# A change to a kernel

A Trainium2 kernel in raw Bass. Each change is traced through the code before it is run; then its result is given, and at the end why.

## The inputs

From the reference program:

~~~python
kernel_name = 'mk_perceiver_d1_seqx_r8_c4ef7a'
~~~

The reference program's inputs, by name, type and shape:

~~~text
x: float32 [32, 64, 128]
ctx_1024: float32 [32, 128, 128]
mask_SxS2_ik0: int32 [64, 128]
L0_xattn_Wq: float32 [128, 128]
L0_xattn_bq: float32 [128]
L0_xattn_Wk: float32 [128, 128]
L0_xattn_bk: float32 [128]
L0_xattn_Wv: float32 [128, 128]
L0_xattn_bv: float32 [128]
L0_xattn_Wo: float32 [128, 128]
L0_xattn_bo: float32 [128]
L0_attn_A: float32 [32]
L0_attn_Wb: float32 [128, 32]
L0_attn_bb: float32 [32]
L0_attn_Wc: float32 [32, 128]
L0_attn_bc: float32 [128]
L0_attn_Wd: float32 [128, 128]
L0_attn_bd: float32 [128]
L0_attn_Wdelta: float32 [128, 32]
L0_attn_bdelta: float32 [32]
L0_ffn_routers: float32 [4, 128, 16]
L0_ffn_W1: float32 [16, 128, 512]
L0_ffn_W2: float32 [16, 512, 128]
~~~

## The kernel

This version passes the check below. Parts that the changes do not touch are left out, as marked.

~~~python
from contextlib import ExitStack
import concourse.bass as bass
from concourse import mybir
P = 128
F32 = mybir.dt.float32
BF16 = mybir.dt.bfloat16
I32 = mybir.dt.int32
ACT = mybir.ActivationFunctionType
ALU = mybir.AluOpType
AX = mybir.AxisListType.X
EPS = 1e-5
MASKED = -1e30
HEADS = 16
def ds(start, size):
    return bass.ds(start, size)
def perceiver_block(nc, x, ctx, mask, Wq, bq, Wk, bk, Wv, bv, Wo, bo, A, Wb, bb, Wc, bc, Wd, bd,
                    Wdelta, bdelta, routers, W1, W2, out):
    B, S, D = x.shape
    T = ctx.shape[1]
    HD = D // HEADS
    H = A.shape[0]
    L, _, E = routers.shape
    FF = W1.shape[2]
    N = B * S
    NT = N // P
    BT = P // S
    NG = P // H
    GT = NT // NG
    GW = GT * P
    PIECES = NT + E - 1
    PC = 32
    FC = FF // P
    FIRST = 4
    PAIRS = HEADS // 2
    NV = 5
# ... lines 36 to 39 left out
    rows = [nc.dram_tensor(f"token_rows_{i}", (N, D), F32, kind="Internal").ap() for i in range(2)]
    def col(v):
        return v.rearrange("(n a) -> n a", a=1)
    with ExitStack() as stack:
        def sb(name, shape, dt=F32):
            return stack.enter_context(nc.sbuf_tensor(name, shape, dt))
        def sem(name):
            return stack.enter_context(nc.semaphore(name))
        banks = [stack.enter_context(nc.psum_tensor(f"bank{i}", [P, 512], F32)) for i in range(8)]
        wq, wk, wv, wo, wd = (sb(n, [P, D]) for n in ("wq", "wk", "wv", "wo", "wd"))
# ... lines 50 to 59 left out
        ident = sb("ident", [P, P])
# ... lines 61 to 67 left out
        keep_any = sb("keep_any", [P, 1])
        head_of = sb("head_of", [P, HEADS])
        own_head = sb("own_head", [P, 4])
        head_ones = sb("head_ones", [P, 4, 32])
# ... lines 72 to 86 left out
        xln = sb("xln", [P, 2, D])
        cx = sb("cx", [P, 2, BT, D])
        aT = sb("aT", [P, 2, 3 * P])
# ... lines 90 to 93 left out
        vm = sb("vm", [P, 3, BT * 4, 160])
        nmax = sb("nmax", [P, 4, 4])
        pp = sb("pp", [P, 4, 512])
        ppT = sb("ppT", [P, 4, 512])
        rden = sb("rden", [P, P])
        attnT = sb("attnT", [P, 2, P])
# ... lines 100 to 142 left out
        OF_FOUR = 16 * NT // 4
# ... lines 144 to 152 left out
        W_ATT = 16 * len(attention_weights)
        W_LATER = 16 * len(later_weights)
        def each_tile(body):
            for t in range(NT):
                body(t, t % 2, first=t == 0, last=t == NT - 1)
        def layers(eng, body):
            with eng.Fori(0, L // 2) as two:
                for parity in range(2):
                    body(two * 2 + parity, parity, two)
        def piece_steps(step):
            for i in range(PIECES + 2):
                step(i)
        def entry(table, piece, engine, most):
            return nc.values_load(
                table[0:1, piece:piece + 1], engines=[engine], min_val=0, max_val=most,
                skip_runtime_bounds_check_because="the vector engine computes it within these bounds")
        def wait_alone(eng, which, value):
            eng.wait_ge(which, value)
            eng.sem_inc(s["waited_alone"], 1)
        def wait_normalised(eng, nth, q):
            eng.wait_ge(s["ln_even"] if q % 2 == 0 else s["ln_odd"], 2 * nth + (q // 2 + 1))
        block = stack.enter_context(nc.Block())
        @block.sync
        def _(sp):
            sp.dma_start(xs[:, 0:FIRST, :], x_t[:, 0:FIRST, :]).then_inc(s["x_first_loaded"], 16)
            def load_ctx(t, u, first, last):
                if t >= 2:
                    wait_alone(sp, s["tr_done"], t - 1)
                sp.dma_start(cx[:, u, :, :], ctx_t[:, ds(t * BT, BT), :]).then_inc(ctx_loaded[u], 16)
            load_ctx(0, 0, True, False)
            for dst, src in attention_weights:
# ... lines 184 to 200 left out
            def load_next(layer, source):
                wait_alone(sp, s["t_done"], (layer + 2) * 4)
                for u in range(4):
                    wait_alone(sp, scattered[u], (layer + 1) * OF_FOUR)
                for q in range(4):
                    sp.dma_start(cur[:, 4 * q:4 * q + 4, :],
                                 source[q * 4 * P:(q + 1) * 4 * P, :].rearrange("(t p) d -> p t d", p=P)) \
                        .then_inc(cur_loaded[q], 16)
# ... lines 209 to 217 left out
        def _(pool):
# ... lines 219 to 257 left out
            def queries(t, u):
                pool.wait_ge(s["qk_evac"], t + 1)
                if t >= 2:
                    for r in range(4):
                        pool.wait_ge(scored[r], t - 1)
                for b in range(BT):
                    last = g.tensor_tensor(
                        qm[:, u, b, :, :], qT[:, u, b * S:(b + 1) * S].unsqueeze(1).broadcast_to([P, 4, S]),
                        own_head[:].unsqueeze(2).broadcast_to([P, 4, S]), ALU.mult)
                last.then_inc(s["qm_ready"], 1)
            def tile_of(t):
                return xs[:, ds(t, 1), :].rearrange("p a d -> p (a d)")
            def xln_tile(t, u):
                if t >= 2:
                    pool.wait_ge(s["tr_done"], t - 1)
                g.tensor_scalar(xln[:, u, :], tile_of(t), mean[:, ds(t, 1)], rstd[:, ds(t, 1)],
                                ALU.subtract, ALU.mult).then_inc(s["xln_ready"], 1)
            def add_out_bias(t):
                pool.wait_ge(s["xln_ready"], t + 1)
                g.tensor_tensor(tile_of(t), tile_of(t), bor[:], ALU.add).then_inc(s["xo_ready"], 1)
            def pool_tile(t, u, first, last):
                if t + 2 < NT:
                    queries(t + 2, u)
                if t + 4 < NT:
                    xln_tile(t + 4, u)
                    add_out_bias(t + 4)
# ... lines 284 to 303 left out
            def one_layer(layer, parity, two):
                src, dst = rows[parity], rows[1 - parity]
                wait_alone(pool, s["tiles_hot"], layer + 1)
                for n in range(2, NV):
                    last = g.tensor_tensor(carried[:, :, n, :], oht[:],
                                           vals[:, :, n:n + 1].broadcast_to([P, NT, NT]), ALU.mult)
                last.then_inc(s["carried_ready"], 1)
                wait_alone(pool, s["tokens_ready"], layer + 1)
# ... lines 312 to 328 left out
        def _(act):
            a = nc.scalar
            def std_of(n, tiles):
                act.wait_ge(s["stats_ready"], n)
                a.activation(rstd[:, tiles], rstd[:, tiles], ACT.Sqrt).then_inc(s["sqrt_ready"], 1)
            def normalise_odd_quarters(nth):
                act.wait_ge(s["offset_ready"], nth + 1)
                for q in (1, 3):
                    for t in range(4 * q, 4 * q + 4):
                        last = a.activation(cur[:, t, :], xs[:, t, :], ACT.Identity, bias=offset[:, t:t + 1],
                                            scale=rstd[:, t:t + 1])
                    last.then_inc(s["ln_odd"], 1)
            step = [0]
            std_of(1, slice(0, FIRST))
            act.wait_ge(s["w_loaded"], W_ATT)
            a.mul(bqc[:], bqc[:], float(HD) ** -0.5).then_inc(s["act_step"], 1)
            step[0] += 1
            act.wait_ge(s["act_step"], step[0])
            def evac_inputs(t, u):
                act.wait_ge(s["tr_done"], t + 1)
                if t >= 2:
                    act.wait_ge(s["v_done"], t - 1)
                a.copy(aT[:, u, :], banks[4][:, 0:3 * P]).then_inc(s["a_evac"], 1)
            def evac_qk(t, u):
                act.wait_ge(s["qk_done"], t + 1)
                if t >= 2:
                    act.wait_ge(s["qm_ready"], t - 1)
                    for r in range(4):
                        act.wait_ge(scored[r], t - 1)
                a.activation(qT[:, u, :], banks[7][:, 0:P], ACT.Identity, bias=bqc[:, 0:1],
                             scale=float(HD) ** -0.5)
                a.activation(kT[:, u, :], banks[7][:, P:3 * P], ACT.Identity, bias=bkc[:, 0:1],
                             scale=1.0).then_inc(s["qk_evac"], 1)
            def exp_scores(t, r, first):
                n = 4 * t + r
                act.wait_ge(s["nmax_ready"], n + 1)
                if not first:
                    act.wait_ge(s["pt_done"], n - 3)
                for k in range(4):
                    last = a.activation(pp[:, r, k * T:(k + 1) * T], banks[r][:, k * T:(k + 1) * T],
                                        ACT.Exp, bias=nmax[:, r, k:k + 1], scale=1.0)
                last.then_inc(s["exp_done"], 1)
            def evac_pt3(t):
                act.wait_ge(s["pt_done"], 4 * t + 4)
                if t >= 1:
                    act.wait_ge(s["od_done"], t)
                a.copy(ppT[:, 3, :], banks[4][:, :]).then_inc(s["pt_evac_act"], 1)
            def tile(t, u, first, last):
                if t + 1 < NT and not first:
                    evac_qk(t + 1, 1 - u)
                if t + 2 < NT and not first:
                    evac_inputs(t + 2, u)
                if not first:
                    evac_pt3(t - 1)
                for r in range(4):
                    exp_scores(t, r, first)
            evac_inputs(0, 0)
            evac_qk(0, 0)
            evac_inputs(1, 1)
            evac_qk(1, 1)
            evac_inputs(2, 0)
            std_of(2, slice(FIRST, NT))
            each_tile(tile)
            evac_pt3(NT - 1)
            def evac_tiles():
                for q in (1, 3):
                    act.wait_ge(s["t_done"], q + 1)
                    a.copy(curT[:, q * 512:(q + 1) * 512], banks[q][:, :]).then_inc(s["t_evac"], 1)
            std_of(3, slice(0, NT))
            normalise_odd_quarters(0)
            evac_tiles()
            act.wait_ge(s["later_loaded"], W_LATER)
            a.activation(a_tmp[:, 0:1], a4[:], ACT.Abs).then_inc(s["act_step"], 1)
            step[0] += 1
            act.wait_ge(s["act_step"], step[0])
            a.activation(a_tmp[:, 1:2], a_tmp[:, 0:1], ACT.Exp, scale=-1.0)
            act.wait_ge(s["scan_mm"], 1)
            a.activation(sC[:], banks[4][:, :], ACT.Abs, bias=bdl4[:, 0:1]).then_inc(s["scan_abs"], 1)
            act.wait_ge(s["scan_abs"], 1)
            a.activation(sC[:], sC[:], ACT.Exp, scale=-1.0).then_inc(s["act_step"], 1)
            step[0] += 1
            act.wait_ge(s["act_step"], step[0])
            a.activation(sC[:], sC[:], ACT.Ln, bias=1.0)
            a.activation(a_tmp[:, 2:3], a_tmp[:, 1:2], ACT.Ln, bias=1.0).then_inc(s["scan_soft"], 1)
            act.wait_ge(s["scan_cum"], 1)
            a.activation(decay[:, :, 1:S + 1], sD[:].rearrange("p (b t) -> p b t", t=S), ACT.Exp,
                         scale=-1.0).then_inc(s["scan_exp"], 1)
            act.wait_ge(s["scan_b"], 1)
            a.activation(sA[:], sD[:], ACT.Exp).then_inc(s["scan_exp"], 1)
            std_of(4, slice(0, NT))
            normalise_odd_quarters(1)
            def one_layer(layer, parity, two):
                done = layer * 4 + 4
                for q in (0, 2):
                    act.wait_ge(s["t_done"], done + (q + 1))
                    a.copy(curT[:, q * 512:(q + 1) * 512], banks[q][:, :]).then_inc(s["t_evac"], 1)
                act.wait_ge(s["sh_ready"], layer + 1)
                a.activation(ex[:], ex[:], ACT.Exp).then_inc(s["ex_ready"], 1)
                wait_alone(act, s["pieces_ready"], layer + 1)
                def step(i):
                    if i < PIECES:
                        e = entry(piece_expert, i, mybir.EngineType.Activation, E - 1)
                        if i >= 2:
                            act.wait_ge(s["h_mm"], layer * PIECES + (i - 1))
                        a.copy(w1_piece[:, i % 2, :], w1[:, ds(e * FF, FF)]).then_inc(s["w1_staged"], 1)
                    if i < NT:
                        act.wait_ge(s["xT_mm"], layer * NT + (i + 1))
                        a.copy(xT[:, i * P:(i + 1) * P], banks[i % 2][:, 0:P]).then_inc(s["xT_evac"], 1)
                    if 0 <= i - 1 < PIECES:
                        j = i - 1
                        act.wait_ge(s["h_mm"], layer * PIECES + (j + 1))
                        if j >= 2:
                            act.wait_ge(s["h_ready"], layer * PIECES + (j - 1))
                        a.activation(th[:, j % 2, :], banks[2 + j % 2][:, :], ACT.Tanh, scale=0.5) \
                            .then_inc(s["tanh_done"], 1)
                piece_steps(step)
            layers(act, one_layer)
        @block.tensor
        def _(pe):
            mm = nc.tensor.matmul
            pe.wait_ge(s["consts_pool"], 4)
            def transposes_in(t, u):
                pe.wait_ge(s["xln_ready"], t + 1)
                pe.wait_ge(ctx_loaded[u], (t - u) * 8 + 16)
                if t < 3:
                    if t >= 1:
                        pe.wait_ge(s["a_evac"], t)
                else:
                    pe.wait_ge(s["pt_evac_dve"], 3 * (t - 3) + 1)
                nc.tensor.transpose(banks[4][:, 0:P], xln[:, u, :], ident[:])
                nc.tensor.transpose(banks[4][:, P:2 * P], cx[:, u, 0, :], ident[:])
                nc.tensor.transpose(banks[4][:, 2 * P:3 * P], cx[:, u, 1, :], ident[:]) \
                    .then_inc(s["tr_done"], 1)
            def project_qk(t, u):
                pe.wait_ge(s["a_evac"], t + 1)
                if t >= 1:
                    pe.wait_ge(s["qk_evac"], t)
                mm(banks[7][:, 0:P], wq[:], aT[:, u, 0:P], start=True, stop=True)
                mm(banks[7][:, P:3 * P], wk[:], aT[:, u, P:3 * P], start=True, stop=True) \
                    .then_inc(s["qk_done"], 1)
            def project_v(t, u):
                if t >= 2:
                    pe.wait_ge(s["pt_evac_dve"], 3 * (t - 1))
                elif t == 1:
                    pe.wait_ge(s["v_evac"], 1)
                for b in range(BT):
                    last = mm(banks[5][:, b * D:(b + 1) * D], aT[:, u, (1 + b) * P:(2 + b) * P], wv[:],
                              start=True, stop=True)
                last.then_inc(s["v_done"], 1)
            def scores(t, u, first):
                pe.wait_ge(s["qm_ready"], t + 1)
                pe.wait_ge(s["qk_evac"], t + 1)
                if not first:
                    pe.wait_ge(s["exp_done"], 4 * t)
                for r in range(4):
                    half = slice((r % 2) * S, (r % 2 + 1) * S)
                    mm(banks[r][:, :].rearrange("p (k t) -> p k t", k=4), pair_rows[half, :],
                       mask_bias[half, :].unsqueeze(1).broadcast_to([S, 4, T]), start=True, stop=False)
                for k in range(4):
                    b, pair = k // 2, k % 2
                    for r in range(4):
                        rows_of = slice(32 * r, 32 * r + 32)
                        last = mm(banks[r][:, k * T:(k + 1) * T],
                                  qm[rows_of, u, b, 2 * pair:2 * pair + 2, :].rearrange("p j s -> p (j s)"),
                                  kT[rows_of, u, b * T:(b + 1) * T], start=False, stop=(k == 3))
                        if k == 3:
                            last.then_inc(scored[r], 1)
            def transpose_probs(t, r):
                pe.wait_ge(s["exp_done"], 4 * t + r + 1)
                if r == 3:
                    pe.wait_ge(s["a_evac"], NT if t + 3 >= NT else t + 4)
                elif r == 0 and (t >= 1):
                    pe.wait_ge(s["pt_evac_act"], t)
                elif r == 1:
                    pe.wait_ge(s["v_evac"], NT if t + 1 >= NT else t + 2)
                elif r == 2:
                    pe.wait_ge(s["pt_evac_dve"], 3 * t + 2)
                bank = banks[4] if r in (0, 3) else banks[5]
                for k in range(4):
                    last = nc.tensor.transpose(bank[:, k * P:(k + 1) * P], pp[:, r, k * P:(k + 1) * P],
                                               ident[:])
                last.then_inc(s["pt_done"], 1)
            def values(t, u):
                pe.wait_ge(s["pt_evac_dve"], 3 * t + 3)
                pe.wait_ge(s["pt_evac_act"], t + 1)
                pe.wait_ge(s["v_evac"], t + 1)
                if t >= 1:
                    pe.wait_ge(s["x_updated"], t)
                for which in range(2):
                    for b in range(BT):
                        for j in range(4):
                            at = (2 * b + j // 2) * P + (j % 2) * S
                            for r in range(4):
                                lhsT = vm[:, t % 3, b * 4 + r, 32 * j:32 * j + 32] if which == 0 else head_ones[:, j, :]
                                c = which * P + b * S
                                last = mm(banks[6][32 * r:32 * r + 32, c:c + S], lhsT, ppT[:, r, at:at + S],
                                          start=(which == 0 and b == 0 and j == 0),
                                          stop=(which == 1 and b == 1 and j == 3))
                last.then_inc(s["od_done"], 1)
            def project_out(t, u):
                pe.wait_ge(s["attn_ready"], t + 1)
                mm(banks[6][:, 2 * P:3 * P], attnT[:, u, :], wo[:], start=True, stop=True) \
                    .then_inc(s["wo_done"], 1)
            def tile(t, u, first, last):
                scores(t, u, first)
                if not first:
                    transpose_probs(t - 1, 3)
                if not last:
                    project_v(t + 1, 1 - u)
                if t + 2 < NT:
                    project_qk(t + 2, u)
                if not first:
                    values(t - 1, 1 - u)
                transpose_probs(t, 0)
                transpose_probs(t, 1)
                if t + 3 < NT:
                    transposes_in(t + 3, 1 - u)
                if not first:
                    project_out(t - 1, 1 - u)
                transpose_probs(t, 2)
            transposes_in(0, 0)
            transposes_in(1, 1)
            pe.wait_ge(s["w_loaded"], W_ATT)
            project_v(0, 0)
            project_qk(0, 0)
            project_qk(1, 1)
            transposes_in(2, 0)
            pe.wait_ge(s["consts_dve"], 2)
            each_tile(tile)
            transpose_probs(NT - 1, 3)
            values(NT - 1, 1)
            project_out(NT - 1, 1)
            def stay_warm(bank, products):
                for n in range(products):
                    mm(bank[:, :].rearrange("p (k t) -> p k t", k=4), onesb[:],
                       trib[:].unsqueeze(1).broadcast_to([P, 4, P]), start=True, stop=True)
            def transpose_tiles(wait_for_quarter):
                for q in range(4):
                    wait_for_quarter(q)
                    for k in range(4):
                        last = nc.tensor.transpose(banks[q][:, k * P:(k + 1) * P], cur[:, 4 * q + k, :],
                                                   ident[:])
                    last.then_inc(s["t_done"], 1)
            stay_warm(banks[7], 14)
            transpose_tiles(lambda q: wait_normalised(pe, 0, q))
            pe.wait_ge(s["t_evac"], 4)
            pe.wait_ge(s["later_loaded"], W_LATER)
            for w, bank in ((wdl, banks[4]), (wb, banks[5])):
                for g in range(NG):
                    last = mm(bank[H * g:H * (g + 1), :], w[:], curT[:, g * GW:(g + 1) * GW],
                              start=True, stop=True)
                last.then_inc(s["scan_mm"], 1)
            for k in range(NT):
                mm(banks[k // 4][:, (k % 4) * P:(k % 4 + 1) * P], curT[:, k * P:(k + 1) * P], wd[:],
                   start=(k % 4 == 0), stop=False)
            stay_warm(banks[7], 14)
            pe.wait_ge(s["scan_h"], 1)
            for k in range(NT):
                g, c = k // GT, k % GT
                last = mm(banks[k // 4][:, (k % 4) * P:(k % 4 + 1) * P], sC[:, c * P:(c + 1) * P],
                          wc_own[:, g, :], start=False, stop=(k % 4 == 3))
                if k % 4 == 3:
                    last.then_inc(s["scan_out"], 1)
            stay_warm(banks[7], 24)
            pe.wait_ge(s["w1_loaded"], 16)
            pe.wait_ge(s["w2_loaded"], 16)
            pe.wait_ge(s["x2_ready"], 4)
            def one_layer(layer, parity, two):
# ... lines 597 to 599 left out
                for g in range(4):
                    last = mm(banks[4][32 * g:32 * g + 32, :], rnow[:], curT[:, g * 512:(g + 1) * 512],
                              start=True, stop=True)
                last.then_inc(s["logits_done"], 1)
                pe.wait_ge(s["lgT_ready"], layer + 1)
                for c in range(4):
                    last = nc.tensor.transpose(banks[5][:, c * P:(c + 1) * P], lgT[:, c * P:(c + 1) * P],
                                               ident[:])
                last.then_inc(s["lg_done"], 1)
                stay_warm(banks[7], 10)
                pe.wait_ge(s["oh_ready"], layer + 1)
                def blocks(a, b):
                    return banks[6][:, a * E:b * E]
                for k in range(NT):
                    last = mm(blocks(k + 1, NT + 1).rearrange("p (k e) -> p k e", e=E), onesb[:],
                              ohb[:, k * E:(k + 1) * E].unsqueeze(1).broadcast_to([P, NT - k, E]),
                              start=(k == 0), stop=(k == NT - 1))
                    if k == 0:
                        mm(blocks(0, 1), trib[:], ohb[:, 0:E], start=False, stop=False)
                        mm(blocks(1, NT), trib[:], ohb[:, E:], start=False, stop=False)
                last.then_inc(s["rank_mm"], 1)
                stay_warm(banks[7], 16)
                pe.wait_ge(s["carried_ready"], layer + 1)
                for k in range(NT):
                    if k % (NT // 2) == 0:
                        pe.wait_ge(s["inv_in"], layer * 2 + (k // (NT // 2) + 1))
                    last = mm(banks[4][:, 0:NV * NT], ohr[:, k, :],
                              carried[:, k, :, :].rearrange("p v j -> p (v j)"),
                              start=(k == 0), stop=(k == NT - 1))
                last.then_inc(s["inv_done"], 1)
                stay_warm(banks[7], 10)
                wait_alone(pe, s["pieces_ready"], layer + 1)
                def count(j):
                    return layer * PIECES + j
                tile_of = [entry(piece_tile, 0, mybir.EngineType.PE, NT - 1)]
                def step(i):
                    if i < NT:
                        pe.wait_ge(gathered[i % 4], layer * OF_FOUR + (i // 4 + 1) * 16)
                        if i >= 2:
                            pe.wait_ge(s["xT_evac"], layer * NT + (i - 1))
                        nc.tensor.transpose(banks[i % 2][:, 0:P], xin[:, i % 4, :], ident[:]) \
                            .then_inc(s["xT_mm"], 1)
                    if 0 <= i - 1 < PIECES:
# ... lines 643 to 655 left out
                    if 0 <= i - 2 < PIECES:
# ... lines 657 to 661 left out
                        for c in range(FC):
                            last = mm(banks[6 + j % 2][:, 0:D], hh[:, j % 2, c * P:(c + 1) * P],
                                      w2[:, ds(e * FF + c * P, P)], start=(c == 0), stop=(c == FC - 1))
                        last.then_inc(s["y_mm"], 1)
                piece_steps(step)
                stay_warm(banks[5], 28)
            layers(pe, one_layer)
        @block.vector
        def _(dve):
            v = nc.vector
            step = [0]
            def link(ins):
                ins.then_inc(s["dve_step"], 1)
                step[0] += 1
                dve.wait_ge(s["dve_step"], step[0])
            def tile_stats(t):
                return v.bn_stats(st[:, ds(t, 1), :].rearrange("p a k -> p (a k)"),
                                  xs[:, ds(t, 1), :].rearrange("p a d -> p (a d)")).then_inc(s["x_stats"], 1)
            def finish_stats(n, done, tiles):
                dve.wait_ge(s["x_stats"], done)
                m, gap, r = mean[:, tiles], half_gap[:, tiles], rstd[:, tiles]
                v.tensor_tensor(m, st[:, tiles, 1], st[:, tiles, 4], ALU.add)
                v.tensor_tensor(gap, st[:, tiles, 1], st[:, tiles, 4], ALU.subtract)
                link(v.tensor_tensor(r, st[:, tiles, 2], st[:, tiles, 5], ALU.add))
                v.tensor_scalar(m, m, 0.5, None, ALU.mult)
                v.tensor_tensor(gap, gap, gap, ALU.mult)
                link(v.tensor_scalar(r, r, 1.0 / D, EPS, ALU.mult, ALU.add))
                v.scalar_tensor_tensor(r, gap, 0.25, r, ALU.mult, ALU.add).then_inc(s["stats_ready"], 1)
            def invert_std(n, tiles):
                dve.wait_ge(s["sqrt_ready"], n)
                v.reciprocal(rstd[:, tiles], rstd[:, tiles]).then_inc(s["rstd_ready"], 1)
                dve.wait_ge(s["rstd_ready"], n)
            def normalise_even_quarters():
                v.scalar_tensor_tensor(offset[:], mean[:], -1.0, rstd[:], ALU.mult, ALU.mult) \
                    .then_inc(s["offset_ready"], 1)
                for q in (0, 2):
                    for t in range(4 * q, 4 * q + 4):
                        last = normalise(cur[:, t, :], t)
                    last.then_inc(s["ln_even"], 1)
            def normalise(out, t):
                return v.tensor_scalar(out, xs[:, ds(t, 1), :].rearrange("p a d -> p (a d)"),
                                       mean[:, ds(t, 1)],
                                       rstd[:, ds(t, 1)], ALU.subtract, ALU.mult)
            dve.wait_ge(s["x_first_loaded"], 16)
            for t in range(FIRST):
                tile_stats(t)
            finish_stats(1, FIRST, slice(0, FIRST))
            def make_masks():
                dve.wait_ge(s["consts_pool"], 4)
                v.tensor_reduce(out=own_head[:], in_=head_of[:].rearrange("p (g j) -> p j g", j=4), axis=AX,
                                op=ALU.add).then_inc(s["consts_dve"], 1)
                dve.wait_ge(s["w_loaded"], W_ATT)
                for b in range(BT):
                    v.tensor_copy(bvr2[:, b * D:(b + 1) * D], bvr[:])
                v.tensor_scalar(mask_bias[:], mask_i[:], 0.0, MASKED, ALU.is_equal, ALU.mult)
                link(v.tensor_scalar(keep[:], mask_i[:], 0.0, None, ALU.not_equal))
                v.tensor_reduce(out=keep_any[:], in_=keep[:], axis=AX, op=ALU.max).then_inc(s["consts_dve"], 1)
            def values_evac(t, u):
                dve.wait_ge(s["v_done"], t + 1)
                if t >= 3:
                    dve.wait_ge(s["od_done"], t - 2)
                v.tensor_tensor(vm[:, t % 3, :, :].rearrange("p n (j x) -> p n j x", x=40)[:, :, :, 0:HD],
                                banks[5][:, 0:BT * D].rearrange("p (n j d) -> p n j d", j=4, d=HD),
                                bvr2[:].rearrange("p (n j d) -> p n j d", j=4, d=HD), ALU.add) \
                    .then_inc(s["v_evac"], 1)
            def scores_max(t, r, first):
                dve.wait_ge(scored[r], t + 1)
                if not first:
                    dve.wait_ge(s["exp_done"], 4 * (t - 1) + r + 1)
                v.tensor_reduce(out=nmax[:, r, :], in_=banks[r][:, :].rearrange("p (k t) -> p k t", k=4),
                                axis=AX, op=ALU.max, negate=True).then_inc(s["nmax_ready"], 1)
            def evac_pt(t, r):
                dve.wait_ge(s["pt_done"], 4 * t + r + 1)
                if t >= 1:
                    dve.wait_ge(s["od_done"], t)
                v.tensor_copy(ppT[:, r, :], banks[4 + r % 2 if r < 2 else 5][:, :]).then_inc(s["pt_evac_dve"], 1)
            def attention_out(t, u):
                dve.wait_ge(s["od_done"], t + 1)
                if t >= 2:
                    dve.wait_ge(s["wo_done"], t - 1)
                v.reciprocal(rden[:], banks[6][:, P:2 * P]).then_inc(s["rden_ready"], 1)
                dve.wait_ge(s["rden_ready"], t + 1)
                v.tensor_tensor(attnT[:, u, :], banks[6][:, 0:P], rden[:], ALU.mult).then_inc(s["attn_ready"], 1)
            def residual(t, u):
                xt = xs[:, ds(t, 1), :].rearrange("p a d -> p (a d)")
                dve.wait_ge(s["xo_ready"], t + 1)
                dve.wait_ge(s["wo_done"], t + 1)
                v.scalar_tensor_tensor(xt, banks[6][:, 2 * P:3 * P], keep_any[:, 0:1], xt, ALU.mult, ALU.add) \
                    .then_inc(s["x_updated"], 1)
                dve.wait_ge(s["x_updated"], t + 1)
                tile_stats(t)
            def tile(t, u, first, last):
                if not first:
                    evac_pt(t - 1, 2)
                scores_max(t, 0, first)
                scores_max(t, 1, first)
                if not last:
                    values_evac(t + 1, 1 - u)
                scores_max(t, 2, first)
                scores_max(t, 3, first)
                if not first:
                    attention_out(t - 1, 1 - u)
                evac_pt(t, 0)
                if not first:
                    residual(t - 1, 1 - u)
                evac_pt(t, 1)
            invert_std(1, slice(0, FIRST))
            make_masks()
            values_evac(0, 0)
            dve.wait_ge(s["x_loaded"], 16)
            for t in range(FIRST, NT):
                tile_stats(t)
            finish_stats(2, NT, slice(FIRST, NT))
            invert_std(2, slice(FIRST, NT))
            each_tile(tile)
            evac_pt(NT - 1, 2)
            attention_out(NT - 1, 1)
            residual(NT - 1, 1)
            dve.wait_ge(s["later_loaded"], W_LATER)
            link(v.tensor_tensor(bcr[:], bcr[:], bdr[:], ALU.add))
            finish_stats(3, 2 * NT, slice(0, NT))
            invert_std(3, slice(0, NT))
            normalise_even_quarters()
            for q in (0, 2):
                dve.wait_ge(s["t_done"], q + 1)
                v.tensor_copy(curT[:, q * 512:(q + 1) * 512], banks[q][:, :]).then_inc(s["t_evac"], 1)
            dve.wait_ge(s["scan_abs"], 1)
            link(v.tensor_scalar(sA[:], banks[4][:, :], bdl4[:, 0:1], 0.0, ALU.add, ALU.max))
# ... lines 790 to 792 left out
            link(v.tensor_tensor(sA[:], sA[:], sC[:], ALU.add))
            link(v.tensor_scalar(sB[:], sA[:], a4[:, 0:1], -1.0, ALU.mult, ALU.mult))
            link(v.tensor_tensor_scan(sD[:], not_first[:], sB[:], 0.0, ALU.mult, ALU.add))
            v.tensor_scalar(sD[:], sD[:], -20.0, 20.0, ALU.max, ALU.min).then_inc(s["scan_cum"], 1)
            dve.wait_ge(s["scan_mm"], 2)
            v.scalar_tensor_tensor(sB[:], banks[5][:, :], bb4[:, 0:1], sA[:], ALU.add, ALU.mult) \
                .then_inc(s["scan_b"], 1)
            dve.wait_ge(s["scan_b"], 1)
            dve.wait_ge(s["scan_exp"], 1)
            link(v.tensor_tensor(sB[:].rearrange("p (b t) -> p b t", t=S),
                                 sB[:].rearrange("p (b t) -> p b t", t=S), decay[:, :, 0:S], ALU.mult))
            link(v.tensor_tensor_scan(sC[:], not_first[:], sB[:], 0.0, ALU.mult, ALU.add))
            dve.wait_ge(s["scan_exp"], 2)
            v.tensor_tensor(sC[:], sC[:], sA[:], ALU.mult).then_inc(s["scan_h"], 1)
            dve.wait_ge(s["xb_ready"], 1)
            for q in range(4):
# ... lines 809 to 818 left out
            CHAIN = 33
            def one_layer(layer, parity, two):
                done = [0]
                def chain(ins):
                    ins.then_inc(s["dve_step"], 1)
                    done[0] += 1
                    dve.wait_ge(s["dve_step"], layer * CHAIN + (base_steps + done[0]))
                def ke(ap):
                    return ap.rearrange("p (k e) -> p k e", e=E)
                def over_e(ap):
                    return ap.unsqueeze(2).broadcast_to([P, NT, E])
                def over_k(ap):
                    return ap.unsqueeze(1).broadcast_to([P, NT, E])
# ... lines 832 to 840 left out
                def jc(ap):
                    return ap.rearrange("p (j c) -> p j c", j=4)
# ... lines 843 to 848 left out
                chain(v.tensor_tensor(ke(eq[:]), ke(ex[:]), over_e(mx[:]), ALU.is_equal))
                chain(v.tensor_tensor_scan(nth[:], not_first16[:], eq[:], 0.0, ALU.mult, ALU.add))
                v.scalar_tensor_tensor(ohb[:], nth[:], 1.0, eq[:], ALU.is_equal, ALU.mult) \
                    .then_inc(s["oh_ready"], 1)
                chain(v.tensor_reduce(out=sm[:], in_=ke(ex[:]), axis=AX, op=ALU.add))
# ... lines 854 to 911 left out
                def count(j):
                    return layer * PIECES + j
                def step(i):
                    if 0 <= i - 1 < PIECES:
# ... lines 916 to 919 left out
                        v.scalar_tensor_tensor(hh[:, j % 2, :], th[:, j % 2, :], 1.0, banks[2 + j % 2][:, :],
                                               ALU.add, ALU.mult).then_inc(s["h_ready"], 1)
                    if 0 <= i - 2 < PIECES:
                        j = i - 2
# ... lines 924 to 928 left out
                        v.scalar_tensor_tensor(sorted_tile, banks[6 + j % 2][:, 0:D], wpiece[:, j:j + 1],
                                               sorted_tile, ALU.mult, ALU.add).then_inc(s["y_ready"], 1)
                piece_steps(step)
            layers(dve, one_layer)
# ... lines 933 to 936 left out
_INS = ['x', 'ctx_1024', 'mask_SxS2_ik0', 'L0_xattn_Wq', 'L0_xattn_bq', 'L0_xattn_Wk', 'L0_xattn_bk',
# ... lines 938 to 940 left out
def kernel(**inputs):
# ... lines 942 to 947 left out
    for name in _INS:
        a = _np.ascontiguousarray(inputs[name])
        arrays[f"in_{name}_dram"] = a
        args.append(nc.dram_tensor(f"in_{name}_dram", a.shape, _mybir.dt.from_np(a.dtype), kind="ExternalInput").ap())
    shape = inputs["x"].shape
    args.append(nc.dram_tensor("out_0_dram", shape, _mybir.dt.from_np(_np.dtype("float32")), kind="ExternalOutput").ap())
# ... lines 954 to 957 left out
~~~

## The check

Each version is built for the chip and then run in the instruction-level simulator with its race detector on. The run must end, and the outputs must be finite and agree with the reference within bounds. A version can fail by a data race, a semaphore race, a deadlock, NaN or inf, wrong values, a read of memory that it has not written, or a refusal by the build. The simulator fills memory that was never written with NaN and refuses most reads of bytes that still belong to an earlier tile.

## Change 1, to the kernel above

~~~diff
--- before.py
+++ after.py
@@ -344,15 +344,12 @@
             a.mul(bqc[:], bqc[:], float(HD) ** -0.5).then_inc(s["act_step"], 1)
             step[0] += 1
             act.wait_ge(s["act_step"], step[0])
-            def evac_inputs(t, u):
-                act.wait_ge(s["tr_done"], t + 1)
-                if t >= 2:
-                    act.wait_ge(s["v_done"], t - 1)
-                a.copy(aT[:, u, :], banks[4][:, 0:3 * P]).then_inc(s["a_evac"], 1)
             def evac_qk(t, u):
                 act.wait_ge(s["qk_done"], t + 1)
                 if t >= 2:
                     act.wait_ge(s["qm_ready"], t - 1)
+                    if t >= 4:
+                        act.wait_ge(s["x_updated"], t - 3)
                     for r in range(4):
                         act.wait_ge(scored[r], t - 1)
                 a.activation(qT[:, u, :], banks[7][:, 0:P], ACT.Identity, bias=bqc[:, 0:1],
@@ -368,28 +365,26 @@
                     last = a.activation(pp[:, r, k * T:(k + 1) * T], banks[r][:, k * T:(k + 1) * T],
                                         ACT.Exp, bias=nmax[:, r, k:k + 1], scale=1.0)
                 last.then_inc(s["exp_done"], 1)
-            def evac_pt3(t):
-                act.wait_ge(s["pt_done"], 4 * t + 4)
+            def evac_pt(t, r):
+                act.wait_ge(s["pt_done"], 4 * t + r + 1)
                 if t >= 1:
                     act.wait_ge(s["od_done"], t)
-                a.copy(ppT[:, 3, :], banks[4][:, :]).then_inc(s["pt_evac_act"], 1)
+                a.copy(ppT[:, r, :], banks[4][:, :]).then_inc(s["pt_evac_act"], 1)
             def tile(t, u, first, last):
-                if t + 1 < NT and not first:
+                if not first:
+                    evac_pt(t - 1, 2)
+                if not last and not first:
                     evac_qk(t + 1, 1 - u)
-                if t + 2 < NT and not first:
-                    evac_inputs(t + 2, u)
                 if not first:
-                    evac_pt3(t - 1)
+                    evac_pt(t - 1, 3)
                 for r in range(4):
                     exp_scores(t, r, first)
-            evac_inputs(0, 0)
             evac_qk(0, 0)
-            evac_inputs(1, 1)
             evac_qk(1, 1)
-            evac_inputs(2, 0)
             std_of(2, slice(FIRST, NT))
             each_tile(tile)
-            evac_pt3(NT - 1)
+            evac_pt(NT - 1, 2)
+            evac_pt(NT - 1, 3)
             def evac_tiles():
                 for q in (1, 3):
                     act.wait_ge(s["t_done"], q + 1)
@@ -450,27 +445,30 @@
             def transposes_in(t, u):
                 pe.wait_ge(s["xln_ready"], t + 1)
                 pe.wait_ge(ctx_loaded[u], (t - u) * 8 + 16)
-                if t < 3:
-                    if t >= 1:
-                        pe.wait_ge(s["a_evac"], t)
-                else:
-                    pe.wait_ge(s["pt_evac_dve"], 3 * (t - 3) + 1)
-                nc.tensor.transpose(banks[4][:, 0:P], xln[:, u, :], ident[:])
-                nc.tensor.transpose(banks[4][:, P:2 * P], cx[:, u, 0, :], ident[:])
-                nc.tensor.transpose(banks[4][:, 2 * P:3 * P], cx[:, u, 1, :], ident[:]) \
+                if t == 1:
+                    pe.wait_ge(s["a_evac"], 1)
+                elif t >= 2:
+                    pe.wait_ge(s["v_evac"], t - 1)
+                nc.tensor.transpose(banks[5][:, 0:P], xln[:, u, :], ident[:])
+                nc.tensor.transpose(banks[5][:, P:2 * P], cx[:, u, 0, :], ident[:])
+                nc.tensor.transpose(banks[5][:, 2 * P:3 * P], cx[:, u, 1, :], ident[:]) \
                     .then_inc(s["tr_done"], 1)
             def project_qk(t, u):
                 pe.wait_ge(s["a_evac"], t + 1)
                 if t >= 1:
                     pe.wait_ge(s["qk_evac"], t)
+                if t >= 5:
+                    pe.wait_ge(s["x_updated"], t - 4)
                 mm(banks[7][:, 0:P], wq[:], aT[:, u, 0:P], start=True, stop=True)
                 mm(banks[7][:, P:3 * P], wk[:], aT[:, u, P:3 * P], start=True, stop=True) \
                     .then_inc(s["qk_done"], 1)
             def project_v(t, u):
-                if t >= 2:
-                    pe.wait_ge(s["pt_evac_dve"], 3 * (t - 1))
+                if t == 0:
+                    pe.wait_ge(s["a_evac"], 2)
                 elif t == 1:
-                    pe.wait_ge(s["v_evac"], 1)
+                    pe.wait_ge(s["a_evac"], 3)
+                else:
+                    pe.wait_ge(s["pt_evac_dve"], 2 * (t - 1))
                 for b in range(BT):
                     last = mm(banks[5][:, b * D:(b + 1) * D], aT[:, u, (1 + b) * P:(2 + b) * P], wv[:],
                               start=True, stop=True)
@@ -496,55 +494,64 @@
             def transpose_probs(t, r):
                 pe.wait_ge(s["exp_done"], 4 * t + r + 1)
                 if r == 3:
-                    pe.wait_ge(s["a_evac"], NT if t + 3 >= NT else t + 4)
-                elif r == 0 and (t >= 1):
-                    pe.wait_ge(s["pt_evac_act"], t)
+                    pe.wait_ge(s["pt_evac_act"], 2 * t + 1)
+                elif r == 0 and t >= 1:
+                    pe.wait_ge(s["pt_evac_act"], 2 * t)
                 elif r == 1:
-                    pe.wait_ge(s["v_evac"], NT if t + 1 >= NT else t + 2)
+                    if t + 3 < NT:
+                        pe.wait_ge(s["a_evac"], t + 4)
+                    else:
+                        pe.wait_ge(s["v_evac"], min(t + 2, NT))
                 elif r == 2:
-                    pe.wait_ge(s["pt_evac_dve"], 3 * t + 2)
-                bank = banks[4] if r in (0, 3) else banks[5]
+                    pe.wait_ge(s["pt_evac_dve"], 2 * t + 1)
+                bank = banks[5] if r == 1 else banks[4]
                 for k in range(4):
                     last = nc.tensor.transpose(bank[:, k * P:(k + 1) * P], pp[:, r, k * P:(k + 1) * P],
                                                ident[:])
                 last.then_inc(s["pt_done"], 1)
-            def values(t, u):
-                pe.wait_ge(s["pt_evac_dve"], 3 * t + 3)
-                pe.wait_ge(s["pt_evac_act"], t + 1)
-                pe.wait_ge(s["v_evac"], t + 1)
+            def values(t, u, which):
+                if which == 0:
+                    pe.wait_ge(s["pt_evac_dve"], 2 * t + 2)
+                    pe.wait_ge(s["pt_evac_act"], 2 * t + 2)
+                    pe.wait_ge(s["v_evac"], t + 1)
+                    if t >= 1:
+                        pe.wait_ge(s["attn_ready"], t)
+                for b in range(BT):
+                    for j in range(4):
+                        at = (2 * b + j // 2) * P + (j % 2) * S
+                        for r in range(4):
+                            lhsT = vm[:, t % 3, b * 4 + r, 32 * j:32 * j + 32] if which == 0 else head_ones[:, j, :]
+                            c = which * P + b * S
+                            last = mm(banks[6][32 * r:32 * r + 32, c:c + S], lhsT, ppT[:, r, at:at + S],
+                                      start=(which == 0 and b == 0 and j == 0),
+                                      stop=(which == 1 and b == 1 and j == 3))
+                if which == 1:
+                    last.then_inc(s["od_done"], 1)
+            def project_out(t, u):
+                pe.wait_ge(s["attn_ready"], t + 1)
                 if t >= 1:
                     pe.wait_ge(s["x_updated"], t)
-                for which in range(2):
-                    for b in range(BT):
-                        for j in range(4):
-                            at = (2 * b + j // 2) * P + (j % 2) * S
-                            for r in range(4):
-                                lhsT = vm[:, t % 3, b * 4 + r, 32 * j:32 * j + 32] if which == 0 else head_ones[:, j, :]
-                                c = which * P + b * S
-                                last = mm(banks[6][32 * r:32 * r + 32, c:c + S], lhsT, ppT[:, r, at:at + S],
-                                          start=(which == 0 and b == 0 and j == 0),
-                                          stop=(which == 1 and b == 1 and j == 3))
-                last.then_inc(s["od_done"], 1)
-            def project_out(t, u):
-                pe.wait_ge(s["attn_ready"], t + 1)
-                mm(banks[6][:, 2 * P:3 * P], attnT[:, u, :], wo[:], start=True, stop=True) \
+                pe.wait_ge(s["qk_evac"], min(t + 4, NT))
+                mm(banks[7][:, 3 * P:4 * P], attnT[:, u, :], wo[:], start=True, stop=True) \
                     .then_inc(s["wo_done"], 1)
             def tile(t, u, first, last):
                 scores(t, u, first)
                 if not first:
                     transpose_probs(t - 1, 3)
+                if t + 2 < NT:
+                    project_qk(t + 2, u)
                 if not last:
                     project_v(t + 1, 1 - u)
-                if t + 2 < NT:
-                    project_qk(t + 2, u)
+                if t >= 2:
+                    project_out(t - 2, u)
                 if not first:
-                    values(t - 1, 1 - u)
-                transpose_probs(t, 0)
-                transpose_probs(t, 1)
+                    values(t - 1, 1 - u, 0)
                 if t + 3 < NT:
                     transposes_in(t + 3, 1 - u)
                 if not first:
-                    project_out(t - 1, 1 - u)
+                    values(t - 1, 1 - u, 1)
+                transpose_probs(t, 0)
+                transpose_probs(t, 1)
                 transpose_probs(t, 2)
             transposes_in(0, 0)
             transposes_in(1, 1)
@@ -556,7 +563,9 @@
             pe.wait_ge(s["consts_dve"], 2)
             each_tile(tile)
             transpose_probs(NT - 1, 3)
-            values(NT - 1, 1)
+            project_out(NT - 2, 0)
+            values(NT - 1, 1, 0)
+            values(NT - 1, 1, 1)
             project_out(NT - 1, 1)
             def stay_warm(bank, products):
                 for n in range(products):
@@ -730,11 +739,17 @@
                     dve.wait_ge(s["exp_done"], 4 * (t - 1) + r + 1)
                 v.tensor_reduce(out=nmax[:, r, :], in_=banks[r][:, :].rearrange("p (k t) -> p k t", k=4),
                                 axis=AX, op=ALU.max, negate=True).then_inc(s["nmax_ready"], 1)
+            def evac_inputs(t, u):
+                dve.wait_ge(s["tr_done"], t + 1)
+                if t >= 2:
+                    dve.wait_ge(s["v_done"], t - 1)
+                    dve.wait_ge(s["qk_done"], t - 1)
+                v.tensor_copy(aT[:, u, :], banks[5][:, 0:3 * P]).then_inc(s["a_evac"], 1)
             def evac_pt(t, r):
                 dve.wait_ge(s["pt_done"], 4 * t + r + 1)
                 if t >= 1:
                     dve.wait_ge(s["od_done"], t)
-                v.tensor_copy(ppT[:, r, :], banks[4 + r % 2 if r < 2 else 5][:, :]).then_inc(s["pt_evac_dve"], 1)
+                v.tensor_copy(ppT[:, r, :], banks[4 + r][:, :]).then_inc(s["pt_evac_dve"], 1)
             def attention_out(t, u):
                 dve.wait_ge(s["od_done"], t + 1)
                 if t >= 2:
@@ -746,35 +761,39 @@
                 xt = xs[:, ds(t, 1), :].rearrange("p a d -> p (a d)")
                 dve.wait_ge(s["xo_ready"], t + 1)
                 dve.wait_ge(s["wo_done"], t + 1)
-                v.scalar_tensor_tensor(xt, banks[6][:, 2 * P:3 * P], keep_any[:, 0:1], xt, ALU.mult, ALU.add) \
+                v.scalar_tensor_tensor(xt, banks[7][:, 3 * P:4 * P], keep_any[:, 0:1], xt, ALU.mult, ALU.add) \
                     .then_inc(s["x_updated"], 1)
                 dve.wait_ge(s["x_updated"], t + 1)
                 tile_stats(t)
             def tile(t, u, first, last):
-                if not first:
-                    evac_pt(t - 1, 2)
+                if t >= 2:
+                    attention_out(t - 2, u)
                 scores_max(t, 0, first)
                 scores_max(t, 1, first)
                 if not last:
                     values_evac(t + 1, 1 - u)
                 scores_max(t, 2, first)
                 scores_max(t, 3, first)
-                if not first:
-                    attention_out(t - 1, 1 - u)
+                if t + 3 < NT:
+                    evac_inputs(t + 3, 1 - u)
+                if t >= 2:
+                    residual(t - 2, u)
                 evac_pt(t, 0)
-                if not first:
-                    residual(t - 1, 1 - u)
                 evac_pt(t, 1)
             invert_std(1, slice(0, FIRST))
+            evac_inputs(0, 0)
+            evac_inputs(1, 1)
             make_masks()
             values_evac(0, 0)
+            evac_inputs(2, 0)
             dve.wait_ge(s["x_loaded"], 16)
             for t in range(FIRST, NT):
                 tile_stats(t)
             finish_stats(2, NT, slice(FIRST, NT))
             invert_std(2, slice(FIRST, NT))
             each_tile(tile)
-            evac_pt(NT - 1, 2)
+            attention_out(NT - 2, 0)
+            residual(NT - 2, 0)
             attention_out(NT - 1, 1)
             residual(NT - 1, 1)
             dve.wait_ge(s["later_loaded"], W_LATER)
~~~

### Trace

**Step 1. The hunks in order.** S=64 because `half` spans 2·S=128 rows; BT=2; D=128, T=128; the quarters give NT=16.
- ACT: `evac_inputs` leaves. `evac_qk` gains a wait on `x_updated`. `evac_pt(t, r)` on ACT now serves r=2 and r=3, both from bank 4, so `pt_evac_act` counts 2 per tile.
- - PE `transposes_in`: moves from bank 4 to bank 5, with a new wait on `v_evac`.
- PE `project_qk`, `project_v`: new waits; `pt_evac_dve` counts 2 per tile.
- PE `transpose_probs`: r=0,2,3 use bank 4, r=1 uses bank 5.
- PE `values`: split by `which`. `project_out`: moves from `banks[6][:, 2P:3P]` to `banks[7][:, 3P:4P]` and runs two tiles late.
- PE tile order and epilogue are rewritten.
- DVE: gains `evac_inputs` (bank 5 to `aT`); `residual` reads bank 7; `attention_out` and `residual` run two tiles late; prologue and epilogue are rewritten.

**Step 2. Prologue: can it stall?** PE runs `transposes_in(0)`, then `transposes_in(1)` after `a_evac`≥1. `project_v(0)` waits `a_evac`≥2, then `project_qk(0)` and `project_qk(1)` follow, the latter after `qk_evac`≥1. `transposes_in(2)` waits `v_evac`≥1. DVE issues `evac_inputs(0)`, `evac_inputs(1)`, `make_masks`, `values_evac(0)`, `evac_inputs(2)`. The last needs `tr_done`≥3, `v_done`≥1 and `qk_done`≥1, so both readers of `aT[:,0]` are done. ACT's `evac_qk(0)` and `evac_qk(1)` need only `qk_done`. `finish_stats(2)` precedes the wait for `sqrt_ready`≥2. No cycle. The Pool prologue is left out; its visible waits are on `tr_done` and `qk_evac`, which still advance.

**Step 3. Bank 5, a tile in steady state.** Writers in tile t: `project_v(t+1)`, `transposes_in(t+3)`, `transpose_probs(t,1)`.
- `project_v(t+1)` waits `pt_evac_dve`≥2t, which is `evac_pt(t-1,1)`. Right.
- `transposes_in(t+3)` waits `v_evac`≥t+2, which is `values_evac(t+1)`. Right.
- `transpose_probs(t,1)` waits `a_evac`≥t+4, which is `evac_inputs(t+3)`. Right.

At the end, t=13 waits `v_evac`≥15 after `project_v(14)`, and t=14 waits 16. For t=15 the earlier content is `transpose_probs(14,1)`; `values(14,·,0)` in that tile has already waited `pt_evac_dve`≥30. At tile 0, `project_v(1)` waits `a_evac`≥3. Bank 5 is sound.

**Step 4. Bank 4.** `transpose_probs(t,0)` waits `pt_evac_act`≥2t (r=3 of t-1). r=2 waits `pt_evac_dve`≥2t+1 (r=0 of t). r=3 waits `pt_evac_act`≥2t+1 (r=2 of t). DVE's `banks[4 + r]` gives 4 and 5 for r=0 and 1, matching the writers. The scan matmuls on bank 4 follow `values(15)`, which waited `pt_evac_act`≥32. Sound.

**Step 5. Bank 6 and the accumulation.** Does the split break the group? Each quadrant r gets `start` at which=0, b=0, j=0. The Trainium skill's PSUM page says such a matmul clears the bits of the bank for the written quadrant, so the `which == 1` columns begin by overwriting. Nothing else now writes bank 6 between the halves: `transposes_in` uses bank 5 and `project_out` bank 7. The next start waits `attn_ready`≥t, after DVE has read both halves. Closed.

**Step 6. Deadlock in a middle tile, t=5.** ACT: `evac_pt(4,2)` needs `pt_done`≥19, from PE tile 4. `evac_qk(6)` needs `qk_done`≥7 (PE tile 4) and `x_updated`≥3, which is `residual(2)` in DVE tile 4; that needs `project_out(2)` in PE tile 4. PE tile 5: `project_qk(7)` needs `qk_evac`≥7, from `evac_qk(6)`, `a_evac`≥8 from DVE tile 4, and `x_updated`≥3. `project_out(3)` needs `attn_ready`≥4, at the head of DVE tile 5, whose `od_done`≥4 came in PE tile 4. `values(4,·,0)` needs `pt_evac_act`≥10, after `transpose_probs(4,3)`, already issued. `transposes_in(8)` needs `v_evac`≥7, after `project_v(6)`, already issued; its `xln_ready`≥9 comes from `xln_tile(8)` in Pool tile 4, behind `queries(6)` with `qk_evac`≥7. `transpose_probs(5,2)` needs `evac_pt(5,0)`, behind `residual(3)`, whose `project_out(3)` is earlier. No cycle.

**Step 7. Bank 7 inside the loop.** In tile t, `project_qk(t+2)` and then `project_out(t-2)` write it. Can ACT's `evac_qk(t+2)` read bank 7 while `project_out(t-2)` writes or DVE's `residual(t-2)` reads? `act.wait_ge(s["x_updated"], t - 3)` with index t+2 demands t-1, which means `residual(t-2)` has finished. `project_out(t-2)` waits `qk_evac`≥t+2, so the previous `evac_qk(t+1)` is over. `project_qk(t+2)` waits `x_updated`≥t-2, so `residual(t-3)` is over. At t=2 the waits are `qk_evac`≥4 and, for `evac_qk(4)`, `x_updated`≥1. At t=14, `project_out(12)` waits `qk_evac`≥16 and `x_updated`≥12. The loop is guarded.

**Step 8. Bank 7 after the loop.** `project_out(14)` waits `x_updated`≥14, `project_out(15)` waits `x_updated`≥15. What does PE issue after `project_out(NT - 1, 1)`? The unchanged line

`stay_warm(banks[7], 14)`

issues 14 matmuls with `bank[:, :]` as output, all 512 columns, `start=True`, and no wait in front. DVE meanwhile runs `residual(NT - 1, 1)`, which waits `wo_done`≥16 and then reads `banks[7][:, 3 * P:4 * P]`. `wo_done` reaches 16 when `project_out(15)` completes; PE's next instruction is a `stay_warm` matmul over those same columns. The first later PE wait is `wait_normalised(pe, 0, q)`, behind all 14 products. Before the change the residual read bank 6, so bank 7 was idle here; now nothing orders the read against the warming writes.

**Step 9. Is it only possible, or certain?** No semaphore lies between `wo_done` and the first product on PE, so no schedule supplies an order. The two accesses share bytes, and the PSUM page says a TensorE write and a VectorE read of one bank and quadrant at once raise a collision. Values could also be lost, since the products would overwrite the projection, but the race comes with the read itself.

**Step 10. Remaining places.** `vm` slot (t+1)%3 is guarded by `od_done`≥t-1. `ppT` writes wait `od_done`≥t. `attnT[:,u]` waits `wo_done`≥t-1. `tensor_copy` from PSUM to SBUF in F32 is legal on DVE. `a_evac` is now incremented by DVE alone and `pt_evac_act` by ACT alone, so the counts are unambiguous.

**Step 11. Weighing.** Loop, banks 4 to 6 and the semaphore counts hold up, with no cycle found. The move of the output projection to bank 7 leaves the last tile's read unprotected against `stay_warm(banks[7], 14)`. The forecast is that the race detector reports bank 7 between the PE warming matmul and the DVE residual of tile 15, ahead of any wrong value.

Verdict before the run: it fails with a data race (chance of passing: 4 in 100).

### Result

The version failed with a data race.

~~~text
PsumBankConflict: PSUM bank conflict (core 0): DVE READ(bank7) and the earlier PE WRITE(bank7) both use PSUM bank 7, partitions 0-31, and nothing orders them: the earlier instruction is PE instruction #1742 and engine DVE is only synchronized with PE instructions through #1728.
Prior Instruction I-4836 :  PE Matmult out=[dt.float32@bank7_set:[[512, 128], [1, 512]]] in=[dt.bfloat16@trib_set:[[128, 128], [0, 4], [1, 128]], dt.bfloat16@onesb_set:[[128, 128], [1, 128]]] start_tensor_calc=True stop_tensor_calc=True tile_size=(128, 128) tile_position=(0, 0) 
Current Instruction I-9151 : DVE TensorScalarPtr wait:S[wo_done]>=16 out=[dt.float32@xs_set+1920:[[2048, 128], [1, 128]]] in=[dt.float32@bank7_set+384:[[512, 128], [1, 128]], dt.float32@keep_any_set:[[1, 128], [1, 1]], dt.float32@xs_set+1920:[[2048, 128], [1, 128]]] op0=AluOpType.mult reverse0=False op1=AluOpType.add reverse1=False apply_transpose=False is_tensor_scalar_addr=False is_scalar_tensor_tensor=True is_tensor_tensor_scan=False negate_second_output=False  update:S[x_updated]++1
~~~

## Trying a fix

Step 8 found it: DVE's `wo_done`>=16 read is `residual(15)`; PE #1742 is the last of 14 warming products after #1728. Warming bank 6 instead needs no new wait, because `project_out(15)` already waited `attn_ready`>=16, after bank 6's last reads.

~~~diff
--- before.py
+++ after.py
@@ -579,5 +579,5 @@
                                                    ident[:])
                     last.then_inc(s["t_done"], 1)
-            stay_warm(banks[7], 14)
+            stay_warm(banks[6], 14)
             transpose_tiles(lambda q: wait_normalised(pe, 0, q))
             pe.wait_ge(s["t_evac"], 4)
~~~

The 14 products no longer touch bank 7 while `residual(15)` reads it. Bank 6 is free after `attn_ready`>=16. The next warming of bank 7 comes behind `wait_normalised`, whose normalising follows that residual on DVE. No count changes, so no stall is added. The remaining risk is a second fault that the early stop hid in the rewritten loop or in left-out lines; the banks and counts recounted so far make a pass likely. Chance of passing: 90 in 100.

The patched version passed the check.

The run confirms that, with the 14 products on bank 6, the whole rewritten attention loop passes the check; the patched version was not run on a chip. The patch cures the fault and adds no wait: the products may still overlap `residual(15)`, and no part of the change is given up. No printed line shows another place to mend. The hunks passed together, so none is proven alone.

## Why change 1 failed

The rule comes from the code: `wo_done` orders DVE only behind `project_out(15)`, not behind PE instructions issued after it.

In the starting kernel the residual read bank 6, and PE had already waited for bank 7's last reader, `evac_qk(15)`, with `qk_evac`>=16 in `scores(15)`.

A chip is exposed to harm too: the PSUM page says a TensorE write and a VectorE read of one bank and quadrant at once raise an error and can return wrong data.

The trace in hindsight. The forecast was right. Step 8 decided it, by asking what PE issues after the last `project_out`, and it holds.

Recounted: `x_updated`>=t-1 for `evac_qk(t+2)`, `qk_evac`>=t+2 for `project_out(t-2)`, `pt_evac_act`>=32 for `values(15)`, and the waits of tile 5 all agree with the code. The patched version differs from the failing one only in the warming bank, so its pass supports the closings on banks 4 to 6, the bank 7 loop and the absence of a deadlock, as far as the simulator goes. Step 2 rested partly on the Pool prologue, which is left out.

To carry over. When a change moves a result to another PSUM bank, list the other accesses to that bank, inside the loop and past its end, filler matmuls included, and check that each one in the same quadrants is ordered against the moved write and its reader wherever the two run on different engines; the semaphore that releases the reader does not hold back the engine that raised it.
